# A change to a kernel

A Trainium2 kernel in Tile for eight cores. Each change is traced through the code before it is run; then its result is given, and at the end why.

## The inputs

From the reference program:

~~~python
kernel_name = 'mk_conv_preact_d1_conv_nchw256_d2cb5a'
_drawn_inputs = setup_float32
def setup_float32(seed: int = 0):
    np.random.seed(seed)
    _w = jnp.asarray
    def _rec_inputs():
        import jax
        import jax.numpy as jnp
        _gk = jax.random.key(0)
        x = -0.0003957 + 1 * jax.random.normal(jax.random.fold_in(_gk, 1), (16, 256, 56, 56), jnp.float32)
        return x
    x = _rec_inputs()
    def _L0_conv_setup():
        import jax, jax.numpy as jnp
        import numpy as np
        DIM, K, B, H, W = (256, 7, 16, 56, 56)
        EPS = 1e-05
        def _conv(x, w, pad, groups=1):
            return jax.lax.conv_general_dilated(x, w, window_strides=(1, 1), padding=[(pad, pad), (pad, pad)], dimension_numbers=('NCHW', 'OIHW', 'NCHW'), feature_group_count=groups)
        def _bn(x, g, b, m, v):
            scale = g / jnp.sqrt(v + EPS)
            bias = b - m * scale
            return x * scale[None, :, None, None] + bias[None, :, None, None]
        def _silu(x):
            return x * jax.nn.sigmoid(x)
        key = jax.random.key(0)
        ks = jax.random.split(key, 12)
        f = lambda k_, shp, s=0.05: jax.random.normal(k_, shp, jnp.float32) * s
        d = {'x': jax.random.normal(ks[0], (B, DIM, H, W), jnp.float32), 'w3': f(ks[1], (DIM, DIM, 3, 3)), 'g1': 1.0 + f(ks[2], (DIM,)), 'b1': f(ks[3], (DIM,)), 'm1': f(ks[4], (DIM,)), 'v1': jax.random.uniform(ks[4], (DIM,), jnp.float32) + 0.5, 'w1': f(ks[5], (DIM, DIM, 1, 1)), 'g2': 1.0 + f(ks[6], (DIM,)), 'b2': f(ks[7], (DIM,)), 'm2': f(ks[8], (DIM,)), 'v2': jax.random.uniform(ks[8], (DIM,), jnp.float32) + 0.5, 'dw7': f(ks[9], (DIM, 1, 7, 7)), 'dwk': f(ks[10], (DIM, 1, K, K)), 'g3': 1.0 + f(ks[11], (DIM,)), 'b3': f(ks[11], (DIM,)), 'm3': f(ks[11], (DIM,)), 'v3': jax.random.uniform(ks[11], (DIM,), jnp.float32) + 0.5}
        return d
    _L0_conv_all = _L0_conv_setup()
    _L0_conv_in = {k: v for k, v in _L0_conv_all.items() if k in ('w3', 'g1', 'b1', 'm1', 'v1', 'w1', 'g2', 'b2', 'm2', 'v2', 'dw7', 'dwk', 'g3', 'b3', 'm3', 'v3', )}
    del _L0_conv_all
    return {
        "x": x,
        "L0_conv_w3": _L0_conv_in["w3"],
        "L0_conv_g1": _L0_conv_in["g1"],
        "L0_conv_b1": _L0_conv_in["b1"],
        "L0_conv_m1": _L0_conv_in["m1"],
        "L0_conv_v1": _L0_conv_in["v1"],
        "L0_conv_w1": _L0_conv_in["w1"],
        "L0_conv_g2": _L0_conv_in["g2"],
        "L0_conv_b2": _L0_conv_in["b2"],
        "L0_conv_m2": _L0_conv_in["m2"],
        "L0_conv_v2": _L0_conv_in["v2"],
        "L0_conv_dw7": _L0_conv_in["dw7"],
        "L0_conv_dwk": _L0_conv_in["dwk"],
        "L0_conv_g3": _L0_conv_in["g3"],
        "L0_conv_b3": _L0_conv_in["b3"],
        "L0_conv_m3": _L0_conv_in["m3"],
        "L0_conv_v3": _L0_conv_in["v3"],
    }
def setup_float32(seed=0):
    import zlib
    import numpy as np
    out = dict(_drawn_inputs(seed))
    spreads = {}
    factors = {'L0_conv_b1': 3.752,
     'L0_conv_m1': 3.216,
     'L0_conv_g2': 3.666,
     'L0_conv_b2': 3.26,
     'L0_conv_m2': 3.269,
     'L0_conv_b3': 3.17,
     'L0_conv_m3': 3.018}
    for name, (base, spread) in spreads.items():
        noise = np.random.default_rng([zlib.crc32(name.encode()), seed]).standard_normal(out[name].shape)
        drawn = base * np.exp(spread * noise) if base else spread * noise
        out[name] = jnp.asarray(drawn.astype(out[name].dtype))
    for name, factor in factors.items():
        out[name] = (out[name] * factor).astype(out[name].dtype)
    return out
def setup_inputs():
    return {k: jnp.asarray(v).astype(jnp.bfloat16) for k, v in setup_float32(0).items()}
~~~

## The kernel

This version passes the check below.

~~~python
import concourse.tile as tile
from concourse import mybir, bass
from concourse.libnrt import PhysicalAddress
from concourse.masks import make_identity
from concourse.replica_groups import get_dma_mask_from_physical, logical_to_physical_core_id
BF = mybir.dt.bfloat16
F32 = mybir.dt.float32
HF = mybir.dt.float16
ET = mybir.EngineType
AF = mybir.ActivationFunctionType
ALU = mybir.AluOpType
HW = 3136
W = 56
PW = 62
NB = 7
BW = NB * W
CHUNKS = [[(0, 2), (2, 2), (4, 2), (6, 1)]] * 2 + [[(0, 1), (1, 2), (3, 2), (5, 2)], [(k, 1) for k in range(7)]]
HALVES = [(0, 0), (1, 0), (2, 1)]
PAR = ["g1", "b1", "m1", "v1", "g2", "b2", "m2", "v2", "g3", "b3", "m3", "v3"]
GI = [[3, -2, -2, 1, 1, 0], [0, -2, 2, 2, -2, 0], [0, -2, -2, 4, 4, 12]]
def input_shard_spec():
    return {"x": (("core_a", "core_b", "hbm"), None, None, None)}
def arm_route(arm):
    rank = arm.logical % 8
    lead = (arm.logical - rank) % 128
    pd = logical_to_physical_core_id(lead, arm.node_id_4, trn_type="TRN2")
    mask = get_dma_mask_from_physical(arm.pa.phys, pd)
    while bin(mask).count("1") > 8:
        mask &= mask - 1
    return rank, PhysicalAddress.from_phys(pd), mask
def kernel(tc, ins, outs):
    nc = tc.nc
    out = outs[0]
    x = ins["x"]
    p_ = {k[len("L0_conv_"):]: v for k, v in ins.items() if k.startswith("L0_conv_")}
    outv = out.rearrange("n c h w -> n c (h w)")
    xv = x.rearrange("n (b p) h w -> p n b (h w)", p=128)
    units = [(i, b) for i in range(2) for b in range(2)]
    NC, NU = 4, 4
    parts = {(u, c): 2 if (u, c) in HALVES else 1 for u, cs in enumerate(CHUNKS) for c in range(len(cs))}
    width = {k: CHUNKS[k[0]][k[1]][1] * 8 * W // parts[k] for k in parts}
    gat = {(*k, h): nc.dram_tensor(f"gat{k[0]}{k[1]}{h}", [8, 128, width[k]], BF, kind="Internal")
           for k in parts for h in range(parts[k])}
    Z = nc.dram_tensor("ztab", [256, 147], BF, kind="Internal")
    with tc.sbuf_pool(name="const", bufs=1) as cp, \
            tc.sbuf_pool(name="stacks", bufs=2) as sp, \
            tc.sbuf_pool(name="small", bufs=4) as wp, \
            tc.sbuf_pool(name="evp", bufs=8) as ep, \
            tc.sbuf_pool(name="late1", bufs=1) as lp1, \
            tc.sbuf_pool(name="late", bufs=2) as lp, \
            tc.sbuf_pool(name="reps", bufs=2) as rp, \
            tc.psum_pool(name="psd", bufs=2) as psd, \
            tc.psum_pool(name="psw", bufs=2) as psw:
        xt = {u: cp.tile([128, HW], BF, name=f"xt{u[0]}{u[1]}") for u in units}
        xn = cp.tile([128, 14, NB, PW], BF, name="xn")
        Vb = [cp.tile([128, 6, 58, 14], HF, name=f"V{b}") for b in range(3)]
        V = {(0, 0): Vb[0], (0, 1): Vb[1], (1, 0): Vb[2], (1, 1): Vb[0]}
        wU = cp.tile([128, 2, 2, 3, 6, 128], HF, name="wU")
        wD = cp.tile([112, 32, 8, 56], BF, name="wD")
        dpl = [cp.tile([128, 6, 28, 14], HF, name=f"dpl{h}") for h in range(2)]
        d4 = cp.tile([128, 3, 392], HF, name="d4")
        tt = cp.tile([128, 6, 392], HF, name="tt")
        par = cp.tile([128, 12, 2], BF, name="par")
        Dn = cp.tile([128, 8, BW], BF, name="Dn")
        setup = tc.sbuf_pool(name="setup", bufs=1)
        su = setup.__enter__()
        idn = su.tile([128, 3, 6, 128], HF, name="idn")
        first = tc.sbuf_pool(name="first", bufs=1)
        su0 = first.__enter__()
        kn = su0.tile([128, 2, 2, 49], BF, name="kn")
        kz = su0.tile([128, 2, 147], BF, name="kz")
        ident = su0.tile([128, 128], BF, name="ident")
        w3r = [p.tile([128, 2304], BF, name=f"w3r{m}") for m, p in enumerate((su0, su))]
        w1r = [p.tile([128, 256], BF, name=f"w1r{m}") for m, p in enumerate((su0, su))]
        half = HW // 2
        def load_params(eng, qs):
            for n in range(3):
                for q in qs:
                    eng.dma_start(out=par[:, 4 * n + q, :], in_=p_[PAR[4 * n + q]].rearrange("(b p) -> p b", p=128))
        order = tc.manual_schedule(engines={ET.SP, ET.PE, ET.DVE, ET.Activation, ET.Pool})
        order.__enter__()
        for n, k in enumerate(("dw7", "dwk")):
            nc.sync.dma_start(out=kn[:, n], in_=p_[k].rearrange("(b p) o kh kw -> p b (o kh kw)", p=128))
        nc.scalar.dma_start(out=xt[0, 0][:, 0:half], in_=xv[:, 0, 0, 0:half])
        nc.scalar.dma_start(out=xt[0, 0][:, half:HW], in_=xv[:, 0, 0, half:HW])
        load_params(nc.sync, (3,))
        nc.sync.dma_start(out=w3r[0][:], in_=p_["w3"][0:128].rearrange("o i kh kw -> o (i kh kw)"))
        nc.sync.dma_start(out=w1r[0][:], in_=p_["w1"][0:128].rearrange("o i kh kw -> o (i kh kw)"))
        make_identity(nc, ident[:])
        load_params(nc.gpsimd, (0,))
        G = cp.tile([128, 128], F32, name="G")
        nc.gpsimd.memset(G[:], 0.125)
        g3d = G[:].rearrange("p (a c) -> p a c", c=8)
        nc.gpsimd.affine_select(out=g3d, in_=g3d, compare_op=ALU.is_ge, fill=0.0, base=0,
                                pattern=[[-8, 16], [0, 8]], channel_multiplier=1)
        nc.gpsimd.affine_select(out=g3d, in_=g3d, compare_op=ALU.is_ge, fill=0.0, base=7,
                                pattern=[[8, 16], [0, 8]], channel_multiplier=-1)
        mh = cp.tile([128, 8], F32, name="mh")
        nc.gpsimd.memset(mh[:], -0.5)
        nc.gpsimd.memset(xn[:, :, :, 0:3], 0.0)
        nc.gpsimd.memset(xn[:, :, :, 59:62], 0.0)
        nc.gpsimd.memset(xn[:, 0:3, 0, :], 0.0)
        nc.gpsimd.memset(xn[:, 11:14, 6, :], 0.0)
        nc.vector.memset(kz[:], 0.0)
        nc.vector.memset(wD[:, 0:16].bitcast(F32), 0.0)
        warm = wp.tile([128, 1], F32, name="warm")
        nc.scalar.activation(out=warm[:], in_=ident[:, 0:1], func=AF.Silu)
        for kw_ in range(3):
            for v in range(6):
                nc.scalar.mul(out=idn[:, kw_, v, :], in_=ident[:], mul=float(GI[kw_][v]))
        def late_setup():
            for h in range(2):
                nc.gpsimd.memset(dpl[h][:, 0, :, 0:1], 0.0)
                nc.gpsimd.memset(dpl[h][:, 5, :, 13:14], 0.0)
            for b in range(2):
                v_edges(b)
        def v_edges(b):
            nc.gpsimd.memset(Vb[b][:, :, 0:1, :], 0.0)
            nc.gpsimd.memset(Vb[b][:, :, 57:58, :], 0.0)
        def later_setup():
            load_params(nc.gpsimd, (1, 2))
            nc.gpsimd.memset(wD[:, 16:32].bitcast(F32), 0.0)
        def stats_a(i, b, between=None, lo=0, hi=7, st=None):
            if st is None:
                st = wp.tile([128, 7, 6], F32, name="st")
            for c in range(lo, hi):
                nc.vector.bn_stats(out=st[:, c, :], in_=xt[i, b][:, c * 448:(c + 1) * 448])
                if between:
                    between.get(c, lambda: None)()
            if hi < 7:
                return st
            mv = wp.tile([128, 2], F32, name="mv")
            nc.vector.bn_aggr(out=mv[:], in_=st[:])
            nc.vector.scalar_tensor_tensor(out=mv[:, 1:2], in0=mv[:, 0:1], scalar=mv[:, 0:1], in1=mv[:, 1:2],
                                           op0=ALU.mult, op1=ALU.add)
            return mv
        def stats_b(mv, fill=None, fill2=None, wide=False, pool=False):
            ps = (psd.tile([128, 3, 512], F32, name="psd")[:, 0] if wide else psw.tile([128, BW], F32, name="psw"))[:, 0:2]
            nc.tensor.matmul(ps, lhsT=G[:], rhs=mv[:], start=True, stop=True)
            if fill:
                fill()
            gm = wp.tile([128, 2], F32, name="gm")
            nc.vector.tensor_copy(out=gm[:], in_=ps)
            vg = wp.tile([128, 1], F32, name="vg")
            nc.vector.tensor_mul(out=vg[:], in0=gm[:, 0:1], in1=gm[:, 0:1])
            nc.vector.tensor_scalar(out=vg[:], in0=vg[:], scalar1=gm[:, 1:2], scalar2=-1.0, op0=ALU.subtract, op1=ALU.mult)
            nc.vector.tensor_scalar(out=vg[:], in0=vg[:], scalar1=0.0, scalar2=1e-5, op0=ALU.max, op1=ALU.add)
            rstd = wp.tile([128, 1], F32, name="rstd")
            nc.gpsimd.tensor_tensor(out=rstd[:], in0=vg[:], in1=mh[:, 0:1], op=ALU.pow)
            if fill2:
                fill2()
            nb = wp.tile([128, 1], F32, name="nb")
            eng = nc.gpsimd if pool else nc.vector
            eng.tensor_scalar(out=nb[:], in0=gm[:, 0:1], scalar1=rstd[:], scalar2=-1.0, op0=ALU.mult, op1=ALU.mult)
            return rstd[:], nb[:]
        def normalise(i, b, eng=nc.gpsimd):
            rstd, nb = nrm[i, b]
            x3 = xt[i, b][:].rearrange("p (k r w) -> p r k w", k=NB, r=8)
            for o_, i_ in ((xn[:, 3:11, :, 3:59], x3),
                           (xn[:, 0:3, 1:7, 3:59], x3[:, 5:8, 0:6, :]),
                           (xn[:, 11:14, 0:6, 3:59], x3[:, 0:3, 1:7, :])):
                eng.tensor_scalar(out=o_, in0=i_, scalar1=rstd, scalar2=nb, op0=ALU.mult, op1=ALU.add)
        def stack(i, b, half=None):
            if half != 1:
                stk[i, b] = sp.tile([112, 16, NB, PW], BF, name="stk")
            t = stk[i, b]
            for g in range(16) if half is None else range(8 * half, 8 * half + 8):
                nc.sync.dma_start(out=t[:, g].rearrange("p k w -> p (k w)"),
                                  in_=xn[8 * g:8 * g + 8].rearrange("p r k w -> p (r k w)"))
        def dw_table():
            nc.vector.tensor_add(out=kz[:, :, 49:98], in0=kn[:, 0], in1=kn[:, 1])
            nc.sync.dma_start(out=Z[:, :].rearrange("(b p) f -> p b f", p=128), in_=kz[:])
        def dw_weights(b):
            z = Z[:, :]
            for c in range(8):
                src = bass.AP(z.tensor, (128 * b + c) * 147, [[7, 14], [8 * 147, 16], [1, 56]])
                nc.sync.dma_start(out=wD[14 * c:14 * c + 14, 16 * b:16 * b + 16, c, :], in_=src)
        ve = cp.tile([128, 3, 2], F32, name="ve")
        rs = cp.tile([128, 3, 2], F32, name="rs")
        sc = cp.tile([128, 3, 2], F32, name="sc")
        bi = cp.tile([128, 3, 2], F32, name="bi")
        b12 = cp.tile([128, 2], F32, name="b12")
        p4 = par[:].rearrange("p (n q) b -> p n q b", q=4)
        def bn_a():
            nc.vector.tensor_scalar(out=ve[:], in0=p4[:, :, 3, :], scalar1=1e-5, scalar2=None, op0=ALU.add)
            nc.gpsimd.tensor_tensor(out=rs[:], in0=ve[:], in1=mh[:, 0:6].rearrange("p (a b) -> p a b", b=2), op=ALU.pow)
        def bn_s():
            nc.vector.tensor_mul(out=sc[:], in0=rs[:], in1=p4[:, :, 0, :])
        def bn_b():
            nc.vector.tensor_mul(out=bi[:], in0=sc[:], in1=p4[:, :, 2, :])
            nc.vector.tensor_sub(out=bi[:], in0=p4[:, :, 1, :], in1=bi[:])
            nc.vector.tensor_add(out=b12[:], in0=bi[:, 0, :], in1=bi[:, 1, :])
        t1 = [p.tile([128, 256], F32, name=f"t1{m}") for m, p in enumerate((su0, su))]
        def dense_scale(m):
            hv = w3r[m][:].bitcast(HF)
            if m == 0:
                nc.scalar.mul(out=t1[m][:], in_=w1r[m][:], mul=sc[:, 1, m:m + 1])
                nc.scalar.mul(out=hv, in_=w3r[m][:], mul=sc[:, 0, m:m + 1])
            else:
                nc.vector.tensor_scalar(out=t1[m][:], in0=w1r[m][:], scalar1=sc[:, 1, m:m + 1], scalar2=None, op0=ALU.mult)
                nc.vector.tensor_scalar(out=hv, in0=w3r[m][:], scalar1=sc[:, 0, m:m + 1], scalar2=None, op0=ALU.mult)
        def dense_join(m):
            c3 = w3r[m][:].bitcast(HF).rearrange("p (i t) -> p i t", t=9)[:, :, 4]
            nc.vector.tensor_add(out=c3, in0=c3, in1=t1[m][:])
        def dense_weights(m, n):
            kb, kh = divmod(n, 3)
            s3 = w3r[m][:].bitcast(HF).rearrange("p (i t) -> p i t", t=9)
            ps = psd.tile([128, 3, 512], F32, name="psd")
            for kw_ in range(3):
                lt = s3[:, kb * 128:(kb + 1) * 128, kh * 3 + kw_]
                for h in range(2):
                    lo = 1 if (h == 0 and kw_ > 0) else 0
                    hi = 2 if (h == 1 and kw_ == 1) else 3
                    nc.tensor.matmul(ps[:, h, lo * 128:hi * 128], lhsT=lt, rhs=idn[:, kw_, h * 3 + lo:h * 3 + hi, :],
                                     start=kw_ == 0, stop=kw_ == 2)
            nc.scalar.mul(out=wU[:, m, kb, kh, :, :].rearrange("p (h v) o -> p h (v o)", h=2), in_=ps[:, 0:2, 0:384], mul=1.0 / 12.0)
        def planes(i, b, h, slot, parts=range(3), pool=True):
            rstd, nb = nrm[i, b]
            d = dpl[slot]
            x4 = xt[i, b][:, h * half:(h + 1) * half].rearrange("p (h t q) -> p h t q", h=28, q=4)
            io = [(d[:, 1:5].rearrange("p k h t -> p k (h t)"), x4.rearrange("p h t q -> p q (h t)")),
                  (d[:, 0, :, 1:14], x4[:, :, 0:13, 3]),
                  (d[:, 5, :, 0:13], x4[:, :, 1:14, 0])]
            for k in parts:
                if pool:
                    nc.gpsimd.tensor_scalar(out=io[k][0], in0=io[k][1], scalar1=rstd, scalar2=nb, op0=ALU.mult, op1=ALU.add)
                else:
                    nc.scalar.activation(out=io[k][0], in_=io[k][1], func=AF.Identity, bias=nb, scale=rstd)
        def transform(i, b, h, slot, part=None):
            D = dpl[slot][:].rearrange("p k h t -> p k (h t)")
            o = V[i, b][:, :, 1 + 28 * h:29 + 28 * h, :].rearrange("p v h t -> p v (h t)")
            sub, add, ts = nc.vector.tensor_sub, nc.vector.tensor_add, nc.vector.tensor_scalar
            if part == 1:
                return transform_out(o)
            ts(out=d4[:], in0=D[:, 0:3], scalar1=4.0, scalar2=None, op0=ALU.mult)
            sub(out=tt[:, 0:2], in0=D[:, 3:5], in1=d4[:, 1:3])
            sub(out=tt[:, 2:4], in0=D[:, 3:5], in1=D[:, 1:3])
            sub(out=tt[:, 4], in0=d4[:, 0], in1=d4[:, 2])
            ts(out=tt[:, 2], in0=tt[:, 2], scalar1=2.0, scalar2=None, op0=ALU.mult)
            sub(out=tt[:, 5], in0=D[:, 5], in1=D[:, 3])
            if part is None:
                transform_out(o)
        def transform_out(o):
            sub, add = nc.vector.tensor_sub, nc.vector.tensor_add
            add(out=o[:, 1:4:2], in0=tt[:, 1:4:2], in1=tt[:, 0:3:2])
            sub(out=o[:, 2:5:2], in0=tt[:, 1:4:2], in1=tt[:, 0:3:2])
            add(out=o[:, 0], in0=tt[:, 4], in1=tt[:, 3])
            nc.vector.scalar_tensor_tensor(out=o[:, 5], in0=tt[:, 2], scalar=-2.0, in1=tt[:, 5], op0=ALU.mult, op1=ALU.add)
        def dw_step(b, stk, j):
            ps = psw.tile([128, BW], F32, name="psw")
            for d in range(7):
                for h in range(2):
                    g = 2 * j + h
                    lt = wD[:, 16 * b + g].rearrange("p c (o k) -> p k (c o)", k=7)[:, d]
                    nc.tensor.matmul(ps[64 * h:64 * h + 64, :], lhsT=lt, rhs=stk[:, g, :, d:d + W],
                                     start=d == 0, stop=d == 6, tile_position=(0, 64 * h))
            ev = ep.tile([128, BW], BF, name="ev")
            nc.scalar.copy(out=ev[:], in_=ps[:])
            return lambda: nc.sync.dma_start(out=Dn[16 * j:16 * j + 16].rearrange("p o f -> p (o f)"), in_=ev[:])
        nrm, stk = {}, {}
        ch = {}
        dw_table()
        nc.sync.dma_start(out=xt[0, 1][:], in_=xv[:, 0, 1, :])
        dw_weights(0)
        mv = stats_a(0, 0, {4: bn_a, 6: bn_s})
        dense_scale(0)
        nrm[0, 0] = stats_b(mv)
        dense_join(0)
        normalise(0, 0, nc.vector)
        late_setup()
        stack(0, 0)
        nc.sync.dma_start(out=w3r[1][:], in_=p_["w3"][128:256].rearrange("o i kh kw -> o (i kh kw)"))
        nc.sync.dma_start(out=w1r[1][:], in_=p_["w1"][128:256].rearrange("o i kh kw -> o (i kh kw)"))
        for b in range(2):
            nc.sync.dma_start(out=xt[1, b][:], in_=xv[:, 1, b, :])
        dense_weights(0, 0)
        dense_weights(0, 2)
        dense_weights(0, 3)
        planes(0, 0, 0, 0, [0], False)
        dense_weights(0, 5)
        planes(0, 0, 0, 0, [1, 2], False)
        mv = stats_a(0, 1)
        mvs = {}
        def stats1(b, lo, hi):
            mvs[b] = stats_a(1, b, lo=lo, hi=hi, st=mvs.get(b))
        def stats2(b):
            nrm[1, b] = stats_b(mvs[b], pool=True)
        def dw_phase(u, slots):
            i, b = units[u]
            held = []
            for j in range(8):
                held.append(dw_step(b, stk[i, b], j))
                for f in slots.get(j, ()):
                    f()
                if u == 0 or u < NU - 1 and j >= 4:
                    for f in held:
                        f()
                    held.clear()
            return held
        def stats01():
            nrm[0, 1] = stats_b(mv, wide=True)
        def scale1():
            dense_scale(1)
            dense_join(1)
        dw_phase(0, {
            0: [stats01, lambda: transform(0, 0, 0, 0), lambda: dense_weights(0, 1), lambda: planes(0, 1, 0, 1)],
            1: [lambda: dense_weights(0, 4), lambda: transform(0, 1, 0, 1), scale1, lambda: normalise(0, 1)],
            2: [lambda: planes(0, 0, 1, 0, [0], False), lambda: planes(0, 1, 1, 1)],
            3: [lambda: planes(0, 0, 1, 0, [1, 2], False), lambda: transform(0, 0, 1, 0), later_setup],
            4: [lambda: transform(0, 1, 1, 1), bn_b],
        })
        first.__exit__(None, None, None)
        stack(0, 1)
        dw_weights(1)
        groups = [list(range(8))]
        def d_mm(u, c):
            i, b = units[u]
            b0, nb_ = CHUNKS[u][c]
            R, N = nb_ * 8, nb_ * 8 * 14
            ps = psd.tile([128, 3, 512], F32, name="psd")
            for kb, v in ((kb, v) for kb in range(2) for v in range(6)) if c == 0 else ((kb, v) for v in range(6) for kb in range(2)):
                for n in range(3 * kb, 3 * kb + 3):
                    kh = n % 3
                    nc.tensor.matmul(ps[:, v // 2, (v % 2) * N:(v % 2) * N + N], lhsT=wU[:, b, kb, kh, v, :],
                                     rhs=V[i, kb][:, v, b0 * 8 + kh:b0 * 8 + kh + R, :], start=n == 0 and (c > 0 or v % 2 == 0),
                                     stop=n == 5 and (c > 0 or v % 2 == 1))
            ch[u, c] = ps
        def d_ev(u, c):
            N = CHUNKS[u][c][1] * 8 * 14
            ps = ch[u, c]
            mt = lp1.tile([128, 6, 224], HF, name="m")
            m = mt[:].rearrange("p v f -> p (v f)")[:, 0:6 * N].rearrange("p (v f) -> p v f", v=6)
            nc.scalar.copy(out=m.rearrange("p (h v) f -> p h (v f)", v=2), in_=ps[:, :, 0:2 * N])
            ch[u, c] = m
        def d_a(u, c, between=None):
            N = CHUNKS[u][c][1] * 8 * 14
            m = ch[u, c]
            sd = lp1.tile([128, 4, 224], HF, name="sd")[:, :, 0:N]
            m13, m24 = m[:, 1:5:2, :], m[:, 2:5:2, :]
            nc.vector.tensor_add(out=sd[:, 0:2], in0=m13, in1=m24)
            nc.vector.tensor_sub(out=sd[:, 2:4], in0=m13, in1=m24)
            m05 = m[:, 0:6:5, :]
            hs = lp1.tile([128, 3, 224], HF, name="hs")[:, :, 0:N]
            nc.vector.tensor_scalar(out=hs[:, 0], in0=sd[:, 1], scalar1=0.5, scalar2=None, op0=ALU.mult)
            nc.vector.tensor_scalar(out=hs[:, 1], in0=sd[:, 3], scalar1=4.0, scalar2=None, op0=ALU.mult)
            nc.vector.tensor_scalar(out=hs[:, 2], in0=sd[:, 1], scalar1=2.0, scalar2=None, op0=ALU.mult)
            y4 = lp.tile([128, 4, 224], HF, name="y4")[:, :, 0:N]
            t2 = lp1.tile([128, 2, 224], HF, name="t2")[:, :, 0:N]
            nc.vector.tensor_add(out=t2, in0=m05, in1=sd[:, 0:3:2, :])
            if between:
                between()
            nc.vector.tensor_add(out=y4[:, 0:4:3, :], in0=t2, in1=hs[:, 0:2])
            nc.vector.tensor_add(out=y4[:, 1], in0=sd[:, 2], in1=sd[:, 3])
            nc.vector.tensor_add(out=y4[:, 2], in0=sd[:, 0], in1=hs[:, 2])
            ch[u, c] = y4
        def d_s1(u, c):
            b = units[u][1]
            b0, nb_ = CHUNKS[u][c]
            rep = rp.tile([128, 896], BF, name="rep")[:, 0:nb_ * 448]
            nc.scalar.activation(out=rep.rearrange("p (f q) -> p q f", q=4), in_=ch[u, c], func=AF.Silu,
                                 bias=b12[:, b:b + 1], scale=1.0)
            ch[u, c] = rep
        def d_s2(u, c):
            b = units[u][1]
            nc.scalar.activation(out=ch[u, c], in_=ch[u, c], func=AF.Silu, bias=bi[:, 2, b:b + 1], scale=sc[:, 2, b:b + 1])
        def d_x(u, c):
            xc = xt[units[u]][:, chunk_cols(u, c)]
            nc.vector.tensor_add(out=xc, in0=xc, in1=ch[u, c])
            for h in range(parts[u, c]):
                send(u, c, h)
        def send_cols(u, c, h):
            lo = CHUNKS[u][c][0] * 448 + h * width[u, c]
            return slice(lo, lo + width[u, c])
        def chunk_cols(u, c):
            b0, nb_ = CHUNKS[u][c]
            return slice(b0 * 448, (b0 + nb_) * 448)
        rcv = {}
        flat = {"V2": Vb[2][:].rearrange("p v h t -> p (v h t)").bitcast(BF),
                "V2b": Vb[2][:].rearrange("p v h t -> p (v h t)").bitcast(BF)[:, 2240:], "V1": Vb[1][:].rearrange("p v h t -> p (v h t)").bitcast(BF), "x0": xt[0, 0][:], "x0c": xt[0, 0][:, 1792:HW],
                "x1": xt[0, 1][:], "x1b": xt[0, 1][:, 896:1792], "x1c": xt[0, 1][:, 1792:HW],
                "w0": wU[:, 0].rearrange("p a b c d -> p (a b c d)").bitcast(BF), "xn": xn[:].rearrange("p r k w -> p (r k w)"),
                "xnb": xn[:].rearrange("p r k w -> p (r k w)")[:, 1792:], "d4": d4[:].rearrange("p k f -> p (k f)").bitcast(BF),
                "p0": dpl[0][:].rearrange("p k h t -> p (k h t)").bitcast(BF), "tt": tt[:].rearrange("p k f -> p (k f)").bitcast(BF),
                "p1": dpl[1][:].rearrange("p k h t -> p (k h t)").bitcast(BF)}
        pieces = {(0, 0, 0): [("V2", 5)], (0, 0, 1): [("V2b", 5)], (0, 1, 0): [("r0", 7)], (0, 2, 0): [("r1", 7)],
                  (1, 0, 0): [("r0", 7)], (1, 0, 1): [("r0b", 7)],
                  (1, 1, 0): [("V1", 5)], (1, 2, 0): [("r1", 7)], (1, 3, 0): [("x0", 7)],
                  (2, 1, 0): [("p0", 5), ("d4", 2)], (2, 1, 1): [("p1", 5), ("tt", 2)],
                  (2, 2, 0): [("V1", 5), ("xn", 2)], (2, 3, 0): [("r0", 7)],
                  (3, 0, 0): [("w0", 7)], (3, 1, 0): [("r1", 7)], (3, 2, 0): [("r1b", 7)], (3, 3, 0): [("x1", 7)],
                  (3, 4, 0): [("xnb", 7)], (3, 5, 0): [("x0", 7)], (3, 6, 0): [("p0", 5), ("p1", 2)]}
        def land(u, c, h):
            n, r, res = width[u, c], 1, []
            for key, m in pieces.get((u, c, h), ()):
                src = rcv[key] if key in rcv else flat[key]
                res.append((r, m, src[:, 0:m * n].rearrange("p (r f) -> p r f", f=n), True))
                r += m
            if r < 8:
                res.append((r, 8 - r, gat[u, c, h][r:8], False))
            return res
        exchanges = [[(0, 0)], [(0, 1), (0, 2), (0, 3)], [(1, 0)], [(1, 1), (1, 2), (1, 3), (2, 0)],
                     [(2, 1), (2, 2), (2, 3)], [(3, 0), (3, 1), (3, 2), (3, 3)], [(3, 4), (3, 5), (3, 6)]]
        exchanges = [[(*k, h) for k in e for h in range(parts[k])] for e in exchanges]
        blocks, ccs = [], []
        def landing(n):
            return [p[2] for k in exchanges[n] for p in land(*k)]
        def open_exchange():
            n = len(ccs)
            blocks.append(tc.collective(replica_groups=groups, shared_outs=landing(n), sems=len(exchanges[n]) + 1,
                                        alternate_barrier_sems=True, stream=f"s{n % 4}"))
            ccs.append(blocks[n].__enter__())
        unread = {}
        def send(u, c, h):
            src, dst = xt[units[u]][:, send_cols(u, c, h)], land(u, c, h)
            n = [(u, c, h) in e for e in exchanges].index(True)
            cc, chunks, final = ccs[n], exchanges[n], n == len(exchanges) - 1
            k, last = chunks.index((u, c, h)), chunks[-1] == (u, c, h)
            for at, arm in enumerate(tc.SwitchCoreId([ET.Pool], n=256)):
                rank, tpa, mask = arm_route(arm)
                if rank == 0:
                    if k == 0:
                        cc.wait_entry_barrier(synchronizes=landing(n))
                    cc.wait_inc(cc.sems[k], 7 * 8, acquire=[p[2] for p in dst])
                else:
                    r0, _, ap, sb = [p for p in dst if p[0] <= rank < p[0] + p[1]][0]
                    to = ap[:, rank - r0, :] if sb else ap[rank - r0]
                    cc.remote_dma(to, src, remote_sem=cc.sems[k], local_sem=cc.sems[-1],
                                  pid=tpa.pnc, routing_id=tpa.rid, dma_engine_mask=mask)
                    sent = unread.setdefault(at, {})
                    sent.setdefault(n, []).append((cc, bin(mask).count("1"), src))
                    for m in [m for m in sent if (last or u > 0) and (m < n or last and final)]:
                        held = sent.pop(m)
                        held[0][0].wait_inc(held[0][0].sems[-1], sum(h[1] for h in held),
                                            acquire_for_writing=[h[2] for h in held], block_collective=True)
            if k == 0:
                blocks[n].__exit__(None, None, None)
                if c == 0 and u == NU - 1:
                    open_exchange()
        def store(u, c):
            for h in range(parts[u, c]):
                store_part(u, c, h)
        def store_part(u, c, h):
            i, b = units[u]
            bsl, cs, dst = slice(b * 128, (b + 1) * 128), send_cols(u, c, h), land(u, c, h)
            ov = outv[2 + i:16:2, bsl, cs]
            for arm in tc.SwitchCoreId([ET.SP], n=256):
                if arm.logical % 8 == 0:
                    for r0, m, ap, sb in dst:
                        o = ov[r0 - 1:r0 - 1 + m]
                        nc.sync.dma_start(out=o.rearrange("n c f -> c n f") if sb else o, in_=ap)
        def own(u, lo=0, hi=HW):
            i, b = units[u]
            for arm in tc.SwitchCoreId([ET.SP], n=256):
                if arm.logical % 8 == 0:
                    nc.sync.dma_start(out=outv[i, b * 128:(b + 1) * 128, lo:hi], in_=xt[i, b][:, lo:hi])
        def d_t(u, c):
            b0, nb_ = CHUNKS[u][c]
            dv = Dn[:].rearrange("p o (k w) -> p o k w", w=W)[:, ::-1, b0:b0 + nb_, :].rearrange("p o k w -> p k o w")
            r4 = ch[u, c].rearrange("p (k o w) -> p k o w", k=nb_, o=8)
            nc.vector.tensor_add(out=r4, in0=r4, in1=dv)
        def dense_phase(u, fill={}, early=False):
            for c in range(NC):
                if not (early and c == NC - 1):
                    d_mm(u, c)
                d_ev(u, c)
                if early and c == NC - 2:
                    d_mm(u, c + 1)
                    open_exchange()
                if c < NC - 1:
                    mid(u, c)
                for f in fill.get(c, ()):
                    f()
        def mid(u, c):
            if u == 2 and c == 0:
                d_a(u, c)
                d_s1(u, c)
                d_t(u, c)
                d_s2(u, c)
                d_x(u, c)
                return
            more = c > (1 if u == 2 else 0)
            if more:
                d_t(u, c - 1)
                d_s2(u, c - 1)
            d_a(u, c, (lambda: d_x(u, c - 1)) if more else None)
            if c < NC - 2:
                d_s1(u, c)
        def tail(u):
            def t0():
                d_s1(u, 2)
                d_t(u, 2)
                d_a(u, 3)
            def t2():
                d_s2(u, 2)
                d_x(u, 2)
            def t3():
                d_s1(u, 3)
                d_t(u, 3)
            def t4():
                d_s2(u, 3)
                d_x(u, 3)
            return [t0, t2, t3, t4]
        def st(u, c):
            return lambda: store(u, c)
        landp = tc.sbuf_pool(name="landp", bufs=1, reuse_waits="tile")
        d_mm(0, 0)
        d_ev(0, 0)
        open_exchange()
        d_a(0, 0)
        stats1(0, 0, 7)
        for n in range(5):
            dense_weights(1, n)
        d_s1(0, 0)
        d_t(0, 0)
        dense_weights(1, 5)
        setup.__exit__(None, None, None)
        rcvp = landp.__enter__()
        rcv.update({f"r{k}": rcvp.tile([128, 7 * 896], BF, name=f"rcv{k}")[:] for k in range(2)})
        rcv.update({f"r{k}b": rcv[f"r{k}"][:, HW:] for k in range(2)})
        d_mm(0, 1)
        d_s2(0, 0)
        d_x(0, 0)
        open_exchange()
        d_ev(0, 1)
        stats2(0)
        d_a(0, 1)
        d_s1(0, 1)
        normalise(1, 0)
        planes(1, 0, 0, 0)
        d_mm(0, 2)
        d_ev(0, 2)
        mid(0, 2)
        d_mm(0, 3)
        d_ev(0, 3)
        t = tail(0)
        store(0, 0)
        stack(1, 0, 0)
        store(0, 1)
        stack(1, 0, 1)
        dw_phase(1, {
            0: [t[0]],
            1: [t[1], lambda: transform(1, 0, 0, 0, 0), lambda: planes(1, 0, 1, 1)],
            3: [t[2], st(0, 2)],
            4: [t[3], lambda: stats1(1, 0, 7)],
            6: [lambda: v_edges(2)],
            7: [lambda: transform(1, 0, 0, 0, 1), lambda: transform(1, 0, 1, 1, 0)],
        })
        store(0, 3)
        own(0)
        open_exchange()
        dense_phase(1, {0: [lambda: stats2(1), lambda: normalise(1, 1), lambda: planes(1, 1, 0, 0), lambda: planes(1, 1, 1, 1)],
                        1: [lambda: transform(1, 0, 1, 1, 1), lambda: stack(1, 1, 0), st(1, 0), lambda: stack(1, 1, 1)]}, True)
        t = tail(1)
        dw_phase(2, {
            0: [t[0]],
            1: [t[1], lambda: transform(1, 1, 0, 0, 0)],
            3: [t[2], st(1, 1), lambda: transform(1, 1, 0, 0, 1)],
            5: [t[3], lambda: transform(1, 1, 1, 1)],
        })
        open_exchange()
        own(1)
        store(1, 2)
        store(1, 3)
        dense_phase(2)
        t = tail(2)
        store(2, 0)
        open_exchange()
        held = dw_phase(3, {0: [t[0]], 1: [t[1]], 3: [t[2], st(2, 1)], 4: [t[3]]})
        own(2)
        store(2, 2)
        for f in held:
            f()
        store(2, 3)
        last = len(CHUNKS[3]) - 1
        for c in range(last + 1):
            d_mm(3, c)
            d_ev(3, c)
            if c > 0:
                d_s1(3, c - 1)
            d_a(3, c, (lambda: d_t(3, c - 1)) if c > 0 else None)
            if c > 0:
                d_s2(3, c - 1)
                d_x(3, c - 1)
        d_s1(3, last)
        d_t(3, last)
        d_s2(3, last)
        d_x(3, last)
        for c in range(last):
            store(3, c)
        own(3, 0, HW - 448)
        store(3, last)
        own(3, HW - 448, HW)
        landp.__exit__(None, None, None)
        order.__exit__(None, None, None)
~~~

## The check

Each version is built for the chip and then run in the instruction-level simulator with its race detector on. The run must end, and the outputs must be finite and agree with the reference within bounds. A version can fail by a data race, a semaphore race, a deadlock, NaN or inf, wrong values, a read of memory that it has not written, or a refusal by the build. The simulator fills memory that was never written with NaN and refuses most reads of bytes that still belong to an earlier tile. Tile gives a tile its slot at its first write; tiles of one tag take their slots in the order in which the code first writes them, while other ready work may be reordered; a deadlock over slots is found when the kernel is built.

## Change 1, to the kernel above

~~~diff
--- before.py
+++ after.py
@@ -379,16 +379,16 @@
                 "V2b": Vb[2][:].rearrange("p v h t -> p (v h t)").bitcast(BF)[:, 2240:], "V1": Vb[1][:].rearrange("p v h t -> p (v h t)").bitcast(BF), "x0": xt[0, 0][:], "x0c": xt[0, 0][:, 1792:HW],
                 "x1": xt[0, 1][:], "x1b": xt[0, 1][:, 896:1792], "x1c": xt[0, 1][:, 1792:HW],
                 "w0": wU[:, 0].rearrange("p a b c d -> p (a b c d)").bitcast(BF), "xn": xn[:].rearrange("p r k w -> p (r k w)"),
-                "xnb": xn[:].rearrange("p r k w -> p (r k w)")[:, 1792:], "d4": d4[:].rearrange("p k f -> p (k f)").bitcast(BF),
+                "ttb": tt[:].rearrange("p k f -> p (k f)").bitcast(BF)[:, 896:], "d4": d4[:].rearrange("p k f -> p (k f)").bitcast(BF),
                 "p0": dpl[0][:].rearrange("p k h t -> p (k h t)").bitcast(BF), "tt": tt[:].rearrange("p k f -> p (k f)").bitcast(BF),
                 "p1": dpl[1][:].rearrange("p k h t -> p (k h t)").bitcast(BF)}
         pieces = {(0, 0, 0): [("V2", 5)], (0, 0, 1): [("V2b", 5)], (0, 1, 0): [("r0", 7)], (0, 2, 0): [("r1", 7)],
                   (1, 0, 0): [("r0", 7)], (1, 0, 1): [("r0b", 7)],
                   (1, 1, 0): [("V1", 5)], (1, 2, 0): [("r1", 7)], (1, 3, 0): [("x0", 7)],
                   (2, 1, 0): [("p0", 5), ("d4", 2)], (2, 1, 1): [("p1", 5), ("tt", 2)],
-                  (2, 2, 0): [("V1", 5), ("xn", 2)], (2, 3, 0): [("r0", 7)],
+                  (2, 2, 0): [("xn", 6), ("ttb", 1)], (2, 3, 0): [("r0", 7)],
                   (3, 0, 0): [("w0", 7)], (3, 1, 0): [("r1", 7)], (3, 2, 0): [("r1b", 7)], (3, 3, 0): [("x1", 7)],
-                  (3, 4, 0): [("xnb", 7)], (3, 5, 0): [("x0", 7)], (3, 6, 0): [("p0", 5), ("p1", 2)]}
+                  (3, 4, 0): [("V1", 7)], (3, 5, 0): [("x0", 7)], (3, 6, 0): [("p0", 5), ("p1", 2)]}
         def land(u, c, h):
             n, r, res = width[u, c], 1, []
             for key, m in pieces.get((u, c, h), ()):
@@ -540,11 +540,12 @@
         dw_phase(1, {
             0: [t[0]],
             1: [t[1], lambda: transform(1, 0, 0, 0, 0), lambda: planes(1, 0, 1, 1)],
-            3: [t[2], st(0, 2)],
+            3: [t[2]],
             4: [t[3], lambda: stats1(1, 0, 7)],
             6: [lambda: v_edges(2)],
             7: [lambda: transform(1, 0, 0, 0, 1), lambda: transform(1, 0, 1, 1, 0)],
         })
+        store(0, 2)
         store(0, 3)
         own(0)
         open_exchange()
@@ -554,10 +555,11 @@
         dw_phase(2, {
             0: [t[0]],
             1: [t[1], lambda: transform(1, 1, 0, 0, 0)],
-            3: [t[2], st(1, 1), lambda: transform(1, 1, 0, 0, 1)],
+            3: [t[2], lambda: transform(1, 1, 0, 0, 1)],
             5: [t[3], lambda: transform(1, 1, 1, 1)],
         })
         open_exchange()
+        store(1, 1)
         own(1)
         store(1, 2)
         store(1, 3)
~~~

### Trace

1. Hunks in order.
   - `flat` loses `"xnb"` and gains `"ttb"`, the view of `tt` from element 896 on.
   - `pieces[(2,2,0)]` goes from V1 (5) plus xn (2) to xn (6) plus ttb (1). `pieces[(3,4,0)]` goes from xnb (7) to V1 (7).
   - `st(0,2)` leaves slot 3 of `dw_phase(1)`; `store(0, 2)` now follows that phase.
   - `st(1,1)` leaves slot 3 of `dw_phase(2)`; `store(1, 1)` now follows `open_exchange()`. No tile, pool tag or semaphore count changes.

2. Do the new views fit? `tt` is 6*392 = 2352 two-byte elements per partition, so `ttb` has 1456. `CHUNKS[2]` is `[(0,1),(1,2),(3,2),(5,2)]`; chunk 2 is not halved, so its width is 896. xn holds 14*7*62 = 6076 and needs 6*896 = 5376. ttb needs 896. For (3,4) the width is 448; V1 holds 6*58*14 = 4872 and needs 7*448 = 3136. All fit. The key "xnb" appears nowhere else in `pieces`.

3. Do the views overlap other landings of their exchange? Exchange 4 is (2,1,0), (2,1,1), (2,2,0), (2,3,0). Piece `("tt", 2)` has width 448, so it covers tt[0:896]; ttb covers tt[896:1792]. p0, d4, p1, r0 and xn are separate tiles. Exchange 6 holds V1, x0, p0 and p1, all distinct. No overlap.

4. Are ranks and shapes right? In `land(2,2,0)`, r = 1 with m = 6 serves ranks 1 to 6, then r = 7 with m = 1 serves rank 7; r ends at 8, so no gat part is added. Rank 7 sends to `ap[:, 0, :]`, shape [128, 896], matching its source. The store takes `ov[6:7]` rearranged to [128, 1, 896], matching ttb. For (3,4,0), seven rows serve ranks 1 to 7. DMA reaches SBUF in every case, and the view changes keep 2-byte elements.

5. Could xn or tt still be in local use when exchange 4 lands? Opens run: 0 after `d_ev(0,0)`, 1 after `d_x(0,0)`, 2 after `dw_phase(1)`, 3 inside `dense_phase(1, ..., True)`, 4 after `dw_phase(2)`. The last writer of xn is `normalise(1, 1)` and its last readers are `stack(1, 1, 0)` and `stack(1, 1, 1)`, all in `dense_phase(1)`. The last use of tt is `transform(1, 1, 1, 1)` in slot 5 of `dw_phase(2)`. All precede open 4, and `shared_outs=landing(n)` with `wait_entry_barrier(synchronizes=landing(n))` names the enlarged ranges. Afterwards only `store(2, 1)` and `store(2, 2)` read them. Closed.

6. Is V1 free for exchange 6? Units 0 and 1 read Vb[1] as V[0,1]; the last such matmul is `d_mm(1,3)`, issued before open 3. Units 2 and 3 read Vb[2] and Vb[0]. V1 then receives (1,1) in exchange 3, which `store(1, 1)` drains. Exchange 6 opens from `send(3,0,0)` through `if c == 0 and u == NU - 1`, far later in the code, and its `shared_outs` includes V1. The read therefore stands before the reuse.

7. Does moving `store(1, 1)` past open 4 let new arrivals overwrite V1? It would have with the old pieces, where (2,2,0) used V1; a store traced after that open would meet the next landing. Here exchange 4 no longer names V1, and exchange 5 names w0, r1, r1b and x1. The moves agree. `own(1)` and `store(1, 2)` already sit at the same point inside the open block.

8. Exchange 4's entry also loses the dependency on V1's drain. Does something need that? On rank 0 the Pool waits `cc.wait_inc(cc.sems[k], 7 * 8, ...)` for (1,1), (1,2) and (1,3) are coded before open 4, and Pool is in `manual_schedule`. Each chunk keeps its own semaphore index and count of 56. The barrier's lowering is not printed, but no printed count or index changes.

9. `store(0, 2)` reads r1. The next landing in r1 is (1,2,0), exchange 3, opened in `dense_phase(1)`, after the new position. Exchange 2 uses only r0 and r0b, whose prior contents `store(0, 1)` drains earlier.

10. Could the SP moves deadlock? Dn copies at j >= 4 now stand before the two stores instead of behind them; the last of Dn's older readers, `d_t(0,3)` and `d_t(1,3)`, sit in t[2] at slot 3, before the flush at j = 4. The stores wait on receipts whose sends, `d_x(0,2)` in slot 1 and `d_x(1,1)` in `mid(1,2)`, each precede the store that they feed and do not need it. No cycle shows.

11. No fault is found. The riskiest access is the remote write into xn[0:5376] and ttb in exchange 4; it is closed by `shared_outs=landing(n)` at an open after the last stack and transform. The moved V1 read is closed by the absence of V1 from exchanges 4 and 5. Forecast: the version passes, with residual doubt over the collective's unseen barrier lowering.

Verdict before the run: it passes the check (chance of passing: 90 in 100).

### Result

The version passed the check.

## Why change 1 passed

A near version failed with a data race:

~~~text
concourse.bass_interp.WorkerRaceCondition: Worker process crashed during simulation: 1 (exit code 1)
Worker 1 raised bass_rust.RaceCondition: Multi-core race on V1_127: prior op issued by core 0, current op issued by core 4 (detected on core 0)
WRITE(V1_127) without proper synchronization with prior op READ(V1_127) that updates DMAHW1_88 to 272, but this WRITE only waited on DMAHW1_88 >= 240. The prior op is SDMA packets on HWDGE queue of SP (qSPDynamicHW) engines 0,1,2,3,4,5,6,7,8,9,10,11,12,13,14,15 (#127 on engine 0).
[cut]
~~~

From that version to this one:

~~~diff
--- before.py
+++ after.py
@@ -380,5 +380,5 @@
                 "x1": xt[0, 1][:], "x1b": xt[0, 1][:, 896:1792], "x1c": xt[0, 1][:, 1792:HW],
                 "w0": wU[:, 0].rearrange("p a b c d -> p (a b c d)").bitcast(BF), "xn": xn[:].rearrange("p r k w -> p (r k w)"),
-                "xnb": xn[:].rearrange("p r k w -> p (r k w)")[:, 1792:], "d4": d4[:].rearrange("p k f -> p (k f)").bitcast(BF),
+                "ttb": tt[:].rearrange("p k f -> p (k f)").bitcast(BF)[:, 896:], "d4": d4[:].rearrange("p k f -> p (k f)").bitcast(BF),
                 "p0": dpl[0][:].rearrange("p k h t -> p (k h t)").bitcast(BF), "tt": tt[:].rearrange("p k f -> p (k f)").bitcast(BF),
                 "p1": dpl[1][:].rearrange("p k h t -> p (k h t)").bitcast(BF)}
@@ -387,7 +387,7 @@
                   (1, 1, 0): [("V1", 5)], (1, 2, 0): [("r1", 7)], (1, 3, 0): [("x0", 7)],
                   (2, 1, 0): [("p0", 5), ("d4", 2)], (2, 1, 1): [("p1", 5), ("tt", 2)],
-                  (2, 2, 0): [("V1", 5), ("xn", 2)], (2, 3, 0): [("r0", 7)],
+                  (2, 2, 0): [("xn", 6), ("ttb", 1)], (2, 3, 0): [("r0", 7)],
                   (3, 0, 0): [("w0", 7)], (3, 1, 0): [("r1", 7)], (3, 2, 0): [("r1b", 7)], (3, 3, 0): [("x1", 7)],
-                  (3, 4, 0): [("xnb", 7)], (3, 5, 0): [("x0", 7)], (3, 6, 0): [("p0", 5), ("p1", 2)]}
+                  (3, 4, 0): [("V1", 7)], (3, 5, 0): [("x0", 7)], (3, 6, 0): [("p0", 5), ("p1", 2)]}
         def land(u, c, h):
             n, r, res = width[u, c], 1, []
~~~

The weakest place is V1 around exchange 4. Remote pushes of (1,1,0) fill V1 in exchange 3, and `store(1, 1)` drains it. This change puts that store after the `open_exchange()` that follows `dw_phase(2)`. The entry barrier of exchange 4, opened with `shared_outs=landing(n)`, therefore cannot stand for a read traced after the open.

The near version has the same late store but keeps `(2, 2, 0): [("V1", 5), ("xn", 2)]`, so ranks 1 to 5 push into V1. Its message reports core 4 writing V1_127 after an SP-queue DMA read on core 0 that brings DMAHW1_88 to 272. The write had waited only for 240, which is 32 short. The message names no source line, but `store(1, 1)` against (2,2,0) is the only printed pair that fits: in that version V1 receives only (1,1,0) and (2,2,0).

Here `(2, 2, 0): [("xn", 6), ("ttb", 1)]` takes V1 out of exchange 4. V1's next landing is `(3, 4, 0): [("V1", 7)]` in exchange 6, opened inside `send(3, 0, 0)`, after the store. xn and tt have their last local uses before open 4. The original kernel was protected by `st(1, 1)` in slot 3 of `dw_phase(2)`, before that open. The rule, that in this kernel a landing's old readers must precede its exchange's open, comes from code and message.

The trace in hindsight. Step 7 decided it: it asked whether the late `store(1, 1)` exposes V1, said the old pieces would fail, and showed that neither exchange 4 nor exchange 5 names V1 now. The near version's run agrees. Steps 5 and 6 close the replacement landings in xn, tt and V1.

Step 8 is false in "On rank 0 the Pool waits". That `cc.wait_inc` has no `block_collective=True`, so it executes nothing and holds no engine; later accesses to the acquired buffers on that core wait for the 56. Its placement and count are right.

Recounted and correct: 6076 and 5376 for xn, 1456 and 896 for ttb, 4872 and 3136 for V1. Step 8 leaned on the unprinted barrier lowering; the pass settles that doubt for the simulator only, and no chip run is shown.

To carry over. When a store of a landing buffer moves past the open of a later exchange, check that no piece of that exchange lands in the same buffer, and that each replacement buffer's last local use and last store come before the open that reuses it.
